# A change to a kernel

A Trainium2 kernel in raw Bass. Each change is traced through the code before it is run; then its result is given, and at the end why.

## The inputs

The reference program's inputs, by name, type and shape:

~~~text
x: float32 [3125, 128]
src: int32 [53125]
dst: int32 [53125]
edge_type_16: int32 [53125]
edge_type_32: int32 [53125]
L0_gnn_self_weight: float32 [128, 128]
L0_gnn_bases: float32 [2, 128, 128]
L0_gnn_base_weights: float32 [16, 2]
L1_gnn_basis: float32 [2, 4, 128, 128]
L1_gnn_comp: float32 [2, 32, 4]
L1_gnn_loop_w: float32 [2, 128, 128]
L1_gnn_bias: float32 [2, 128]
L2_gnn_W: float32 [128, 128]
L2_gnn_b: float32 [128]
L3_gnn_Wq: float32 [128, 128]
L3_gnn_bq: float32 [128]
L3_gnn_Wk: float32 [128, 128]
L3_gnn_bk: float32 [128]
L3_gnn_Wv: float32 [128, 128]
L3_gnn_bv: float32 [128]
~~~

## The kernel

This version passes the check below. Parts that the changes do not touch are left out, as marked.

~~~python
import math
from collections import namedtuple
from contextlib import ExitStack
import concourse.bass as bass
from concourse import mybir
F32 = mybir.dt.float32
BF16 = mybir.dt.bfloat16
F16 = mybir.dt.float16
I32 = mybir.dt.int32
ALU = mybir.AluOpType
ACT = mybir.ActivationFunctionType
AX_X = mybir.AxisListType.X
P = 128
# ... lines 14 to 16 left out
NT = 25
# ... lines 18 to 22 left out
HEADS, HD = 8, 16
# ... lines 24 to 27 left out
AGW = BMAX + W
# ... lines 29 to 51 left out
KB = 26
CB = EC // KB
TK = 3
TPARTS = math.ceil(KB / TK)
QC = 4
NQ = EC // QC
# ... lines 58 to 61 left out
KQ = KRING // QC
# ... lines 63 to 66 left out
AGA = BMAX + WA
T_ROW = KB * (P + 1)
T_FUT = T_ROW + KB * 2 * (CB + 1)
T_TAB = T_FUT + HEADS * (KB + 1)
# ... lines 71 to 76 left out
READY4 = [ready(t, QC * P) for t in range(NT)]
POST_AT = [math.ceil(r / 4) + 1 for r in READY4]
PAIR_READY = [READY[min(2 * p + 1, NT - 1)] for p in range(PAIRS)]
def room(b):
    done = sum((r + ZLAG // 2 <= b) or (b >= HALF and r <= HALF) for r in PAIR_READY[:PAIRS - 2])
# ... lines 82 to 92 left out
C_ID = 0
C_I = C_ID + P
# ... lines 95 to 102 left out
C_W = C_ROOM + NG
def constants():
# ... lines 105 to 107 left out
    c[:, C_ID:C_ID + P] = np.eye(P)
# ... lines 109 to 113 left out
    same_head = (r[:, None] % HEADS) == (r[None, :] % HEADS)
    c[:, C_SL:C_SL + P] = same_head & (r[:, None] // HEADS == CB - 1)
    c[:, C_SF:C_SF + P] = -1.0 * (same_head & (r[:, None] // HEADS == 0))
# ... lines 117 to 132 left out
def bc(ap, axis, n):
    ap = ap.unsqueeze(axis)
    return ap.broadcast_to([*ap.shape[:axis], n, *ap.shape[axis + 1:]])
Engines = namedtuple("Engines", "sync gpsimd tensor scalar vector")
def program(nc, a, out):
# ... lines 138 to 142 left out
    with ctx:
# ... lines 144 to 149 left out
        con = sb("con", [P, C_W])
# ... lines 151 to 154 left out
        XH = sb("XH", [P, 2 * NT, D])
# ... lines 156 to 158 left out
        cont = sb("cont", [P, KB])
        s_arr = [ctx.enter_context(nc.semaphore(f"s_arr{k}")) for k in range(GP)]
        with ExitStack() as mid:
            sums = sum_layers(nc, mid, a, d, con, dst_s, base4, n_f, ns_i, XH, idx, shared, cont, s_arr)
        att, wiped = attention(nc, ctx, out, d, con, dst_s, base4, ns_i, XH, idx, shared, cont, s_arr)
# ... lines 164 to 188 left out
def tables(shared):
    pen = shared[:, 0:T_ROW].rearrange("p (k e) -> p k e", k=KB)
    pen_r = shared[0:1, T_ROW:T_FUT].rearrange("p (k b c) -> p k b c", k=KB, b=2)
    pen_f = shared[0:1, T_FUT:T_TAB].rearrange("p (h k) -> p h k", h=HEADS)
    tab = shared[:, T_TAB:T_W].rearrange("p (s f) -> p s f", f=4)
    return pen, pen_r, pen_f, tab
def sum_layers(nc, ctx, a, d, con, dst_s, base4, n_f, ns_i, XH, idx, shared, cont, s_arr):
# ... lines 196 to 201 left out
    ident = con[:, C_ID:C_ID + P]
    ones_row = con[0:1, C_ONE:C_ONE + P]
    iota = con[:, C_I:C_I + W]
    agg = sb("agg", [P, 4, AGW])
# ... lines 206 to 229 left out
    S = sb("S", [P, SRING * GR, 4 * W])
# ... lines 231 to 239 left out
    spread = sb("spread", [CB, CB, HEADS], BF16)
# ... lines 241 to 277 left out
    typ_b = agg[0:NSTEP, 2, 0:1024].bitcast(BF16).rearrange("p (f e) -> p f e", f=4)
    pick_b = agg[0:NSTEP, 2, 1024:1024 + NSTEP // 4 * P // 2].bitcast(BF16)
    oht = agg[:, 2, 1024 + NSTEP // 4 * P // 2:1536 + NSTEP // 4 * P // 2].bitcast(BF16).rearrange(
        "p (k e) -> p k e", k=2)
    pick = agg[0:NSTEP, 3, 0:NSTEP // 4 * P]
    runs_flat = agg[:].rearrange("p b n -> p (b n)")[0:CB, 2 * AGW:2 * AGW + KB * (P + 2)].bitcast(I32)
    runs = runs_flat.rearrange("p (k e) -> p k e", k=KB)
    steps = runs_flat.bitcast(F32).rearrange("p (k e) -> p k e", k=KB)
    jump_at = 2 * AGW + KB * (P + 2)
    jumps = agg[:].rearrange("p b n -> p (b n)")[0:CB, jump_at:jump_at + KB * (P + 1) // 2].bitcast(BF16).rearrange(
        "p (k e) -> p k e", k=KB)
    ends = agg[0:1, 0, 0:2 * (EC + 1)].bitcast(I32).rearrange("p (b c) -> p b c", b=2)
    eq_r = agg[0:1, 1, 0:2 * EC].rearrange("p (b c) -> p b c", b=2)
    eq_f = agg[0:1, 1, 2 * EC:2 * EC + KB]
    bends = agg[:, 1, 2 * EC + KB:2 * EC + 3 * KB].bitcast(I32).rearrange("p (b k) -> p b k", b=2)
# ... lines 293 to 298 left out
    s_idx, s_dst, s_typ, s_con, s_ww, s_b = (sem(f"s_{k}") for k in ("idx", "dst", "typ", "con", "ww", "b"))
# ... lines 300 to 367 left out
    def sync(sp):
# ... lines 369 to 386 left out
        def store_pair(l, p):
            here, there = pair_place(p)
            sp.wait_ge(s_bad, pair_adds(l, p))
            if (n := sum(q % 2 == 1 and q < p for q in pairs_of(l))) > 0:
# ... lines 391 to 398 left out
        def sums_body(l):
# ... lines 400 to 414 left out
            for k in range(2):
                if (n := sum(p % 2 == k for p in pairs_of(l))) > 0:
# ... lines 417 to 451 left out
    def gpsimd(pool):
# ... lines 453 to 467 left out
        def post_body():
# ... lines 469 to 473 left out
            for n in range(TPARTS):
                ks = slice(n * TK, min((n + 1) * TK, KB))
# ... lines 476 to 492 left out
    def tensor(pe):
# ... lines 494 to 536 left out
        def transposed(l, t, coefs):
# ... lines 538 to 543 left out
            pe.transpose(p_xt[:, 0:D], l.x_in[:, t, :], ident).then_inc(s_xtr, 1)
        def product(l, t):
# ... lines 546 to 550 left out
            for b in range(l.nb):
                pe.matmul(p_o[:, 0:D], agg[:, b, rows], l.weights[b], start=(b == 0), stop=False)
# ... lines 553 to 601 left out
        def last_transposed(u):
# ... lines 603 to 605 left out
            for j in range(min(2, NT - 2 * u)):
                last = pe.transpose(p_xt[:, j * D:(j + 1) * D], XA[:, 2 * u + j, :], ident)
            last.then_inc(s_xtr, 1)
        def table_rows(n):
            ks = slice(n * TK, min((n + 1) * TK, KB))
# ... lines 611 to 650 left out
    def scalar(act, wiped):
        act.dma_start(con[:], a["con"]).then_inc(s_con, 16)
# ... lines 653 to 678 left out
        def deviation(t):
# ... lines 680 to 682 left out
            act.activation(std[:, t % 2, :], mv[:, t % 2, 1:2], ACT.Sqrt, bias=con[:, C_EPS:C_EPS + 1],
                           scale=1.0).then_inc(s_std, 1)
        def deviations(u):
# ... lines 686 to 690 left out
            act.activation(std[:, two, 0], mv[:, two, 1], ACT.Sqrt, bias=con[:, C_EPS:C_EPS + 1], scale=1.0).then_inc(s_std, 1)
# ... lines 692 to 696 left out
        def wipe(k):
            for ap in wiped:
                n = ap.shape[1]
                act.activation(ap[:, k * n // DUOS:(k + 1) * n // DUOS],
                               bc(con[:, C_ONE:C_ONE + 1], 2, (k + 1) * n // DUOS - k * n // DUOS)[:, 0], ACT.Copy,
                               scale=0.0).then_inc(s_wipe, 1)
        def chunk_tables(n):
            ks = slice(n * TK, min((n + 1) * TK, KB))
# ... lines 705 to 712 left out
        def sums_body(l):
            if l.n == 2:
                act.wait_ge(s_it, 9)
                act.activation(agg[:].rearrange("p b n -> p (b n)"), agg[:].rearrange("p b n -> p (b n)"), ACT.Copy,
# ... lines 717 to 739 left out
        act.activation(b_q, b_q, ACT.Copy, scale=float(HD) ** -0.5).then_inc(s_bq, 1)
        act.activation(agg[:].rearrange("p b n -> p (b n)"), bc(con[:, C_ONE:C_ONE + 1], 2, 4 * AGW)[:, 0], ACT.Copy,
# ... lines 742 to 746 left out
    def vector(dve):
        dve.memset(work[:, 0:w_1], 0.0).then_inc(s_part, 1)
        dve.memset(agg[:, 0:2, :], 0.0).then_inc(s_part, 1)
        dve.wait_ge(s_dst, 48)
        dve.tensor_tensor(rel_0[:].rearrange("p (g k) -> p g k", k=GR), dst_s[:].rearrange("p (g k) -> p g k", k=GR),
                          bc(base_b[:], 2, GR), ALU.subtract).then_inc(s_prep, 1)
        dve.tensor_tensor(span_r[:, 0], last_b, base_b[:], ALU.subtract).then_inc(s_prep, 1)
        dve.wait_ge(s_prep, 2)
        dve.tensor_scalar(span_r[:, 1], span_r[:, 0], 683.0, None, ALU.mult).then_inc(s_np, 1)
        dve.wait_ge(s_con, 16)
        dve.tensor_tensor(late_r, base_b[:], con[:, C_LIM:C_LIM + NG], ALU.is_lt).then_inc(s_np, 1)
# ... lines 758 to 773 left out
        dve.tensor_copy(spread[:], bc(con[0:CB, C_ID:C_ID + CB], 2, HEADS))
# ... lines 775 to 785 left out
        dve.tensor_tensor(full_r, base_b[:], con[:, C_ROOM:C_ROOM + NG], ALU.is_gt).then_inc(s_fl, 1)
        dve.tensor_tensor(runs_r, firsts[:, 0:EC], lasts[:, 1:EC + 1], ALU.is_equal).then_inc(s_fl, 1)
        dve.tensor_scalar(neg_f, npass_f, -1.0, None, ALU.mult)
# ... lines 789 to 798 left out
        dve.tensor_scalar(f_ok, f_no, -1.0, 1.0, ALU.mult, ALU.add).then_inc(s_fl, 1)
        dve.scalar_tensor_tensor(npf[:, N_IT:N_IT + 1], f_no, 1.0, npass_f, ALU.add, ALU.mult).then_inc(s_fl, 1)
        dve.wait_ge(s_fl, 8)
        dve.tensor_copy(np_i[:, 1:2], npf[0:1, N_IT:N_IT + 1])
        dve.tensor_scalar(np_i[:, 2:3], npf[0:1, N_BAD:N_BAD + 1], float(NT), None, ALU.mult).then_inc(s_fl, 1)
# ... lines 804 to 808 left out
        dve.scalar_tensor_tensor(key_f[:], high_i, float(W), rel_0[:], ALU.mult, ALU.add).then_inc(s_part, 1)
        dve.tensor_copy(lo_f[:], low_i).then_inc(s_part, 1)
        dve.wait_ge(s_part, 7)
        n_w, sweeps = n_f[:, 2:3], con[:, C_I:C_I + NSW]
# ... lines 813 to 815 left out
        dve.tensor_tensor(late4[:], base4[:], con[:, C_LIM4:C_LIM4 + NQ], ALU.is_lt).then_inc(s_n4, 1)
        dve.wait_ge(s_n4, 2)
        dve.tensor_scalar(span4[:, 1], span4[:, 0], 410.0, None, ALU.mult).then_inc(s_n4, 1)
# ... lines 819 to 828 left out
        dve.scalar_tensor_tensor(n_f[:, 3:4], n_f[:, 3:4], 1.0, n_w, ALU.add, ALU.mult).then_inc(s_n4, 1)
# ... lines 830 to 832 left out
        dve.tensor_scalar(width, sweeps, float(WA), None, ALU.mult).then_inc(s_tb, 1)
        dve.wait_ge(s_tb, 2)
        dve.tensor_scalar(back, later, n_w, -float(WA), ALU.mult, ALU.mult).then_inc(s_tb, 1)
        dve.scalar_tensor_tensor(tab[:, :, 1], later, float(NP), width, ALU.mult, ALU.max)
        dve.tensor_scalar(tab[:, :, 2], sweeps, n_w, None, ALU.not_equal)
        dve.tensor_scalar(tab[:, :, 3], later, -1.0, -LOW, ALU.add, ALU.mult)
        dve.wait_ge(s_tb, 3)
        dve.scalar_tensor_tensor(tab[:, :, 0], width, 1.0, back, ALU.mult, ALU.add).then_inc(s_tb, 1)
# ... lines 841 to 844 left out
        def coef_eq(s):
# ... lines 846 to 848 left out
            dve.tensor_scalar(oht[:, s % 2, :], p_a[:], con[:, C_REL:C_REL + 1], None,
                              ALU.is_equal).then_inc(s_eq, 1)
        def factors(l, g):
# ... lines 852 to 857 left out
            for k in range(GR):
                c = c0 + k
                last = dve.scalar_tensor_tensor(S[:, slot + k, 0:l.nb * W].rearrange("p (b w) -> p b w", w=W),
                                                bc(iota, 1, l.nb), rel[:, c:c + 1],
                                                bc(coef[:, c, l.f0:l.f0 + l.nb], 2, W), ALU.is_equal, ALU.mult)
            last.then_inc(s_S, 1)
        def add(l, g):
# ... lines 865 to 870 left out
            elif l.n == 2:
                dve.wait_ge(s_keep, 1)
            elif l.n == 1:
                dve.wait_ge(s_clr, 1)
            dve.wait_ge(s_mm, g + 1)
            place = agg[:, 0:l.nb, bass.ds(off, W)]
# ... lines 877 to 898 left out
        def pair_events(l, i):
            for n, p in enumerate(pairs_of(l)):
                if i == pair_slot(l, p) and p % 2 == 1:
                    k = sum(q % 2 == 1 for q in pairs_of(l)[:n])
# ... lines 903 to 908 left out
                if i == pair_slot(l, p) + ZLAG and p < PAIRS - 2:
                    dve.wait_ge(s_ast[p % 2], 16 * sum(q % 2 == p % 2 for q in pairs_of(l)[:n + 1]))
# ... lines 911 to 913 left out
        def residual(l, t):
            if t == 0:
                dve.wait_ge(s_xin, 16 if l.n == 0 else 16 * NT)
            if l.kind == "tanh_res":
                dve.wait_ge(s_tanh, t + 1)
                dve.scalar_tensor_tensor(y[:, t % 2, :], act_o[:, t % 2, :], M1, XA[:, t, :], ALU.mult,
# ... lines 920 to 936 left out
        def normalise(t):
            dve.wait_ge(s_rs, t + 1)
            dve.tensor_scalar(XA[:, t, :], y[:, t % 2, :], mv[:, t % 2, 0:1], rstd[:, t % 2, :], ALU.subtract,
                              ALU.mult).then_inc(s_done, 1)
        def split(t, step, values, n, after):
# ... lines 942 to 949 left out
            elif step == 2:
                ins = dve.tensor_copy(row[:, 1, :], r[:, 0])
            elif step == 3:
# ... lines 953 to 965 left out
        def iteration_start():
# ... lines 967 to 969 left out
            dve.tensor_scalar(GOF, Z, float(NP), float(NP), ALU.mult, ALU.add).then_inc(s_it, 1)
            dve.wait_ge(s_it, 3)
            dve.tensor_scalar(idx2[:], idx[:], GOF, None, ALU.add).then_inc(s_it, 1)
            dve.scalar_tensor_tensor(PAS, Z, neg_f, itc[:], ALU.mult, ALU.add).then_inc(s_it, 1)
            dve.tensor_scalar(offs_i[:, 0:1], Z[0:1], 2.0 * NP, None, ALU.mult).then_inc(s_it, 1)
            dve.tensor_scalar(offs_i[:, 1:2], Z[0:1], float(NP), 2.0 * NP, ALU.mult, ALU.add).then_inc(s_it, 1)
            dve.wait_ge(s_it, 5)
            dve.tensor_scalar(SHIFT, PAS, float(W), None, ALU.mult).then_inc(s_it, 1)
# ... lines 978 to 983 left out
            dve.tensor_scalar(four, four, M1, None, ALU.mult).then_inc(s_it, 1)
            dve.tensor_scalar(wz[:], w_lin[:], Z, None, ALU.mult).then_inc(s_it, 1)
            dve.tensor_scalar(bz[:], b_rows[:, 2 * D:3 * D], Z[0:1], None, ALU.mult).then_inc(s_it, 1)
            dve.tensor_scalar(w_loop[:, 1, :], w_loop[:, 1, :], M1, None, ALU.mult).then_inc(s_it, 1)
# ... lines 988 to 990 left out
            dve.scalar_tensor_tensor(w_b, w_b, M1, wz[:], ALU.mult, ALU.add).then_inc(s_it, 1)
            dve.scalar_tensor_tensor(b_b, b_b, M1[0:1], bz[:], ALU.mult, ALU.add).then_inc(s_it, 1)
# ... lines 993 to 1027 left out
        def row_tables(n):
# ... lines 1029 to 1032 left out
            elif n == 1:
                ins = dve.tensor_tensor(eq_r[:, 0], ends[:, 0, 0:EC], ends[:, 0, 1:EC + 1], ALU.is_equal)
            elif n == 2:
                ins = dve.tensor_tensor(eq_r[:, 1], ends[:, 1, 0:EC], ends[:, 1, 1:EC + 1], ALU.is_equal)
            elif n == 3:
                ins = dve.tensor_tensor(eq_f, ends[:, 1, 0:EC:CB], ends[:, 1, CB:EC + 1:CB], ALU.is_equal)
            elif n == 4:
                dve.wait_ge(s_row, 4)
                ins = dve.tensor_scalar(pen_r[:, :, 0, 1:CB + 1], eq_r[:, 0].rearrange("p (k c) -> p k c", c=CB), -1.0,
                                        -LOW, ALU.add, ALU.mult)
            elif n == 5:
                ins = dve.tensor_scalar(pen_r[:, :, 1, 0:CB], eq_r[:, 1].rearrange("p (k c) -> p k c", c=CB), -1.0,
                                        -LOW, ALU.add, ALU.mult)
            else:
                ins = dve.tensor_scalar(pen_f[:, :, 0:KB], bc(eq_f, 1, HEADS), -1.0, -LOW, ALU.add, ALU.mult)
            ins.then_inc(s_row, 1)
        def last_front(u):
# ... lines 1050 to 1055 left out
            dve.tensor_tensor(y[:, two, :], p_g[:, u % 3, 0:n * D].rearrange("p (t d) -> p t d", d=D), bc(b_lin, 1, n),
# ... lines 1057 to 1067 left out
        def last_back(u, aside):
# ... lines 1069 to 1073 left out
            for j in range(n):
                t, k = 2 * u + j, two.start + j
                last = dve.tensor_scalar(XH[:, t:t + NT + 1, :][:, bass.ds(aside, 1), :].rearrange("p a d -> p (a d)"),
                                         y[:, k, :], mv[:, k, 0:1], rstd[:, k, :], ALU.subtract, ALU.mult)
            last.then_inc(s_done, 1)
        def keys_values(u):
# ... lines 1080 to 1083 left out
            dve.tensor_tensor(kv_s[:, u % 3, 0:n, :], p_d[:, u % 3, 0:n * 2 * D].rearrange("p (t d) -> p t d", t=n),
                              bc(b_kv, 1, n), ALU.add).then_inc(s_kv, 1)
        def scaled(g):
# ... lines 1087 to 1090 left out
            dve.scalar_tensor_tensor(q_f[:, g % 3, 0:n, :], p_d[:, (DUOS + g) % 3, 0:n * D].rearrange("p (t d) -> p t d", d=D),
                                     float(HD) ** -0.5, bc(b_q, 1, n), ALU.mult, ALU.add).then_inc(s_q[0], 1)
# ... lines 1093 to 1112 left out
                for k in (1, 2):
                    if 0 <= i - k < QGROUPS:
                        rest(i - k, k)
        def pass_close():
            dve.reg_add(turn, turn, 1)
            dve.wait_ge(s_end, dve.snap(turn, min_val=1, max_val=1000) * 4)
            dve.nop(nofuse=True)
            dve.sem_clear(per_pass)
            dve.sem_inc(s_go, 1)
        for l in L[0:2]:
            dve.tensor_copy(rel[:], rel_0[:]).then_inc(s_lay, 1)
            dve.tensor_copy(base_w[:], base_b[0:1, :]).then_inc(s_lay, 1)
            dve.wait_ge(s_lay, 2 + 2 * l.n)
            with dve.Fori(0, npass):
                sums_body(l)
                dve.wait_ge(s_it, 2)
                dve.wait_ge(s_bad, 2 * HALF)
                pass_close()
        with dve.Fori(0, iterations(dve)):
            iteration_start()
            sums_body(L[2])
            dve.wait_ge(s_da, len(DENSE))
            pass_close()
        gathered = dve.alloc_register("gathered_dve")
        dve.reg_mov(gathered, turn)
        post_body()
        pass_close()
        return gathered
    return Engines(sync, gpsimd, tensor, scalar, vector)
def attention(nc, ctx, out, d, con, dst_s, base4, ns_i, XH, idx, shared, cont, s_arr):
    def sb(name, shape, dt=F32):
        return ctx.enter_context(nc.sbuf_tensor(name, shape, dt))
    def psum(name, shape):
        return ctx.enter_context(nc.psum_tensor(name, shape, F32))
    def sem(name):
        return ctx.enter_context(nc.semaphore(name))
    ident = con[:, C_ID:C_ID + P]
    iota = con[:, C_I:C_I + WA]
    one = con[0:1, C_ONE:C_ONE + 1]
    pen, pen_r, pen_f, tab = tables(shared)
    G = sb("G2", [P, KRING, 2 * D])
    agg = sb("agg2", [P, 2, AGA])
    SC = sb("SC", [P, EC, HEADS])
    cur = sb("cur", [P, 4])
    q_off = sb("q_off", [1, NQ], I32)
    base_w = sb("base_w2", [1, NQ], I32)
    rel = sb("rel2", [P, EC])
    idb = sb("idb", [P, P], BF16)
    oh1 = sb("oh1", [P, OH1, CB, WA])
    ohn = sb("ohn", [P, 2, CB, QR * WA], BF16)
    oht = sb("oht2", [QR * WA, QRING, QC * P], BF16)
    QW = sb("QW", [QR * WA, QRING, D], BF16)
    x3, prod = XH[:, 0:NT], XH[:, NT:NT + CB]
    hs = sb("hs", [P, CB, HEADS])
    FB = sb("FB", [P, 2, P])
    R0 = sb("R0", [1, 2, HEADS, CB + 1])
    R1 = sb("R1", [1, 2, HEADS, CB + 1])
    R2 = sb("R2", [1, 2, P])
    pen_b = sb("pen_b", [1, 2, 2, HEADS, CB + 1])
    RB = sb("RB", [1, HEADS, KB + 1])
    fut = sb("fut", [1, 2, HEADS, KB + 1])
    ic = sb("ic", [P, 2])
    M = sb("M", [P, 2, P])
    Dt = sb("Dt", [P, P])
    pT = sb("pT", [P, P])
    ps = sb("ps", [P, 2, CB, HEADS])
    al = sb("al", [P, 2])
    PV = sb("PV", [P, VRING, QC, D])
    zt = sb("zt", [P, 2, HEADS])
    zr = sb("zr", [P, 2, HEADS])
    ot = XH[:, NT + CB:NT + CB + 2]
    y = XH[:, NT + CB + 2:NT + CB + 4]
    bn6 = sb("bn62", [P, 2, 6])
    mv = sb("mv2", [P, 2, 2])
    std = sb("std2", [P, 2, 1])
    rstd = sb("rstd2", [P, 2, 1])
    o_s = XH[:, NT + CB + 4:NT + CB + 4 + OR]
    p_oh = psum("p_oh", [P, QC * P])
    p_qe = psum("p_qe", [P, 2, QC * D])
    p_sT = psum("p_sT", [P, 512])
    p_sm = psum("p_sm", [P, 512])
    p_bk = psum("p_bk", [P, 512])
    p_w = psum("p_w", [P, 2, 512])
    X_COL, X_DIF, X_OUT = 256, 258, 128
    s_lay, s_keep = sem("s_lay2"), sem("s_keep")
    s_oh1, s_ohn, s_oh, s_ohc, s_qe, s_prod, s_tree, s_sc, s_sT = (
        sem(f"a_{k}") for k in ("oh1", "ohn", "oh", "ohc", "qe", "prod", "tree", "sc", "sT"))
    s_fb, s_rows, s_r0, s_pen, s_scan, s_carry, s_r2, s_cols, s_ic, s_fb2, s_m, s_d = (
        sem(f"a_{k}") for k in ("fb", "rows", "r0", "pen", "scan", "carry", "r2", "cols", "ic", "fb2", "m", "d"))
    s_ex, s_bk, s_ps, s_df, s_a1, s_al, s_rsc, s_pv, s_mm, s_add = (
        sem(f"a_{k}") for k in ("ex", "bk", "ps", "df", "a1", "al", "rsc", "pv", "mm", "add"))
    s_z1, s_z2, s_ot, s_po, s_y, s_bs, s_ba, s_std, s_rs, s_done = (
        sem(f"a_{k}") for k in ("z1", "z2", "ot", "po", "y", "bs", "ba", "std", "rs", "done"))
    s_qw = [sem(f"s_qw{k}") for k in range(QRING)]
    s_os = [sem(f"s_os{k}") for k in range(OR)]
# ... lines 1208 to 1219 stand in the diff
    DVE_STEPS = range(-2, KB + 3)
    def passes(eng, ns, turn, body):
        with eng.Fori(0, ns):
            body()
            eng.reg_add(turn, turn, 1)
            eng.sem_inc(s_end, 1)
            eng.wait_ge(s_go, eng.snap(turn, min_val=1, max_val=1000))
            eng.nop(nofuse=True)
    def flat(ap):
        return ap.rearrange("p h c -> p (h c)")
    def sync(sp):
        turn = sp.alloc_register("turn2_sp")
        sp.reg_mov(turn, 0)
        ns = sp.value_load(ns_i[0:1, 0:1], min_val=1, max_val=NSW)
        regs = [sp.alloc_register(f"qoff{k}") for k in range(QRING)]
        def window(q):
            if q % QRING == 0:
                sp.load(regs, q_off[0:1, q:q + QRING])
            off = sp.snap(regs[q % QRING], min_val=0, max_val=NP)
            if q >= QRING:
                sp.wait_ge(s_qe, q - QRING + 1)
            sp.dma_start(QW[:, q % QRING, :], d["q"][bass.ds(off, WA), :].rearrange("n (s d) -> (n s) d", s=QR)).then_inc(s_qw[q % QRING], 16)
        def store(t):
            rows = min(N - t * P, P)
            sp.wait_ge(s_done, t + 1)
            sp.dma_start(out[t * P:t * P + rows, :], o_s[0:rows, t % OR, :]).then_inc(s_os[t % OR], 16)
        def body():
            sp.wait_ge(s_lay, 2)
            for k in range(-2, KB + 3):
                if batch(k + 2):
                    for j in range(4):
                        window((k + 2) * 4 + j)
                for t in in_step(k - 1):
                    store(t)
            for k in range(OR):
                sp.wait_ge(s_os[k], 16 * len(range(k, NT, OR)))
        passes(sp, ns, turn, body)
    def gpsimd(pool):
        turn = pool.alloc_register("turn2_pool")
        pool.reg_mov(turn, 0)
        ns = pool.value_load(ns_i[0:1, 0:1], min_val=1, max_val=NSW)
        def body():
            for c in range(EC):
                if c >= KRING and c % (2 * QC) == 0:
                    pool.wait_ge(s_pv, (c - KRING) // QC + 2)
                pool.indirect_dma_start(G[:, c % KRING, :], None, d["kv"],
                                        bass.IndirectOffsetOnAxis(ap=idx[:, c:c + 1], axis=0)
                                        ).then_inc(s_arr[c // QC % KQ], 16)
        passes(pool, ns, turn, body)
    def tensor(pe):
        turn = pe.alloc_register("turn2_pe")
        pe.reg_mov(turn, 0)
        ns = pe.value_load(ns_i[0:1, 0:1], min_val=1, max_val=NSW)
        pe.wait_ge(s_pp, 1)
        for j in range(2):
            pe.matmul(p_w[:, j, :], SC[0:1, 0:CB, :].rearrange("p c h -> p (c h)"),
                      SC[0:1, 0:4 * CB, :].rearrange("p c h -> p (c h)"), start=True, stop=True)
        def one_hot_rows(q):
            k, j = q // 4, q % 4
            pe.wait_ge(s_ohn, q + 1)
            if q > 0:
                pe.wait_ge(s_ohc, q)
            for c in range(QC):
                last = pe.matmul(p_oh[0:QR * WA, c * P:(c + 1) * P], ohn[:, k % 2, j * QC + c, :], idb[:],
                                 start=True, stop=True)
            last.then_inc(s_oh, 1)
        def queries(q):
            pe.wait_ge(s_ohc, q + 1)
            pe.wait_ge(s_qw[q % QRING], 16 * (q // QRING + 1))
            if q >= 2:
                pe.wait_ge(s_prod, q - 1)
            for c in range(QC):
                last = pe.matmul(p_qe[:, q % 2, c * D:(c + 1) * D], oht[:, q % QRING, c * P:(c + 1) * P],
                                 QW[:, q % QRING, :], start=True, stop=True)
            last.then_inc(s_qe, 1)
        def rows(k):
            pe.wait_ge(s_fb, k + 1)
            pe.matmul(p_sm[0:1, 0:P], FB[:, 0, P - 1:P], ident, start=True, stop=True)
            pe.matmul(p_sm[0:1, P:2 * P], FB[:, 1, 0:1], ident, start=True, stop=True).then_inc(s_rows, 1)
        def columns(k):
            pe.wait_ge(s_r2, k + 1)
            pe.matmul(p_sm[:, X_COL:X_COL + 1], R2[0:1, 0, :], one, start=True, stop=True)
            pe.matmul(p_sm[:, X_COL + 1:X_COL + 2], R2[0:1, 1, :], one, start=True,
                      stop=True).then_inc(s_cols, 1)
        def difference(k):
            pe.wait_ge(s_m, k + 1)
            pe.matmul(p_sm[:, X_DIF:X_DIF + 1], con[:, C_SL:C_SL + P], M[:, (k - 1) % 2, P - 1:P], start=True,
                      stop=False)
            pe.matmul(p_sm[:, X_DIF:X_DIF + 1], con[:, C_SF:C_SF + P], M[:, k % 2, 0:1], start=False,
                      stop=True).then_inc(s_df, 1)
        def weights_back(k):
# ... lines 1311 to 1318 stand in the diff
            pe.wait_ge(s_pv, q + 1)
            pe.wait_ge(s_oh1, q + 1)
            if q >= 2:
                pe.wait_ge(s_add, q - 1)
            for c in range(QC):
                pe.matmul(p_w[:, q % 2, 0:WA], PV[:, q % VRING, c, :], oh1[:, k % OH1, j * QC + c, :], start=(c == 0),
                          stop=(c == QC - 1))
            for c in range(QC):
                last = pe.matmul(p_w[0:HEADS, q % 2, WA:2 * WA], ps[:, k % 2, j * QC + c, :],
                                 oh1[:, k % OH1, j * QC + c, :], start=(c == 0), stop=(c == QC - 1))
            last.then_inc(s_mm, 1)
        def scores_t(k):
            pe.wait_ge(s_sc, k + 1)
            pe.transpose(p_sT[:, 0:P], SC[:, k * CB:(k + 1) * CB, :].rearrange("p c h -> p (c h)"),
                         ident).then_inc(s_sT, 1)
# ... lines 1334 to 1347 stand in the diff
                now, mid, old, nxt = batch(k), batch(k - 1), batch(k - 2), batch(k + 1)
                if old:
                    window_sums(4 * k - 8)
                if mid:
                    scores_t(k - 1)
                if now:
                    queries(4 * k)
                if old:
                    window_sums(4 * k - 7)
                if now:
                    queries(4 * k + 1)
                if mid:
                    rows(k - 1)
                if old:
                    window_sums(4 * k - 6)
                if now:
                    queries(4 * k + 2)
                if mid:
                    columns(k - 1)
                if nxt:
                    one_hot_rows(4 * k + 4)
                if old:
                    window_sums(4 * k - 5)
                if nxt:
                    one_hot_rows(4 * k + 5)
                if mid:
                    weights_back(k - 1)
                    if k > 1:
                        difference(k - 1)
                if now:
                    queries(4 * k + 3)
                if nxt:
                    one_hot_rows(4 * k + 6)
                    one_hot_rows(4 * k + 7)
                for t in in_step(k):
                    output_t(t)
        passes(pe, ns, turn, body)
    def scalar(act):
        act.preload_act_table(ACT.Exp)
        act.wait_ge(s_pp, 1)
        turn = act.alloc_register("turn2_act")
        act.reg_mov(turn, 0)
        ns = act.value_load(ns_i[0:1, 0:1], min_val=1, max_val=NSW)
        def thrice(q):
            k, j = q // 4, q % 4
            act.wait_ge(s_oh1, q + 1)
            if k >= 2:
                act.wait_ge(s_oh, 4 * (k - 1))
            chunks = slice(j * QC, (j + 1) * QC)
            act.activation(ohn[:, k % 2, chunks].rearrange("p c (w s) -> p c w s", s=QR),
                           bc(oh1[:, k % OH1, chunks], 3, QR), ACT.Copy).then_inc(s_ohn, 1)
        def one_hot_copy(q):
            act.wait_ge(s_oh, q + 1)
            if q >= QRING:
                act.wait_ge(s_qe, q - QRING + 1)
            act.activation(oht[:, q % QRING, :], p_oh[0:QR * WA, :], ACT.Copy).then_inc(s_ohc, 1)
        def rows_copy(k):
            act.wait_ge(s_rows, k + 1)
            act.activation(R0[0:1, 0, :, 1:CB + 1], p_sm[0:1, 0:P].rearrange("p (c h) -> p h c", h=HEADS), ACT.Copy)
            act.activation(R0[0:1, 1, :, 0:CB], p_sm[0:1, P:2 * P].rearrange("p (c h) -> p h c", h=HEADS),
                           ACT.Copy).then_inc(s_r0, 1)
        def penalties(k):
            if k >= 2:
                act.wait_ge(s_scan, k - 1)
            act.activation(pen_b[0:1, k % 2], bc(pen_r[0:1, k], 2, HEADS), ACT.Copy).then_inc(s_pen, 1)
        def rows_ordered(k):
            act.wait_ge(s_scan, k + 1)
            act.activation(R2[0:1, 0].rearrange("p (c h) -> p h c", h=HEADS), R1[0:1, 0, :, 0:CB], ACT.Copy)
            act.activation(R2[0:1, 1].rearrange("p (c h) -> p h c", h=HEADS), R1[0:1, 1, :, 1:CB + 1],
                           ACT.Copy).then_inc(s_r2, 1)
        def columns_copy(k):
            act.wait_ge(s_cols, k + 1)
            act.activation(ic[:], p_sm[:, X_COL:X_COL + 2], ACT.Copy).then_inc(s_ic, 1)
        def weights(k):
            act.wait_ge(s_d, k + 1)
            act.activation(pT[:], Dt[:], ACT.Exp).then_inc(s_ex, 1)
        def weights_copy(k):
            act.wait_ge(s_bk, k + 1)
            if k >= 2:
                act.wait_ge(s_mm, 4 * (k - 1))
            act.activation(ps[:, k % 2].rearrange("p c h -> p (c h)"), p_bk[:, 0:P], ACT.Copy).then_inc(s_ps, 1)
# ... lines 1429 to 1431 left out
        def deviation(t):
# ... lines 1433 to 1435 left out
            act.activation(std[:, t % 2, :], mv[:, t % 2, 1:2], ACT.Sqrt, bias=con[:, C_EPS:C_EPS + 1],
                           scale=1.0).then_inc(s_std, 1)
        def body():
            act.wait_ge(s_lay, 1)
            act.activation(agg[:], agg[:], ACT.Copy, scale=cur[:, 2:3]).then_inc(s_keep, 1)
# ... lines 1441 to 1468 left out
    def vector(dve, turn_sums):
        dve.tensor_copy(idb[:], ident)
        dve.memset(RB[:], LOW).then_inc(s_pp, 1)
        dve.wait_ge(s_pp, 1)
        turn = dve.alloc_register("turn2_dve")
        dve.reg_mov(turn, 0)
        ns = dve.value_load(ns_i[0:1, 0:1], min_val=1, max_val=NSW)
        add_regs = [dve.alloc_register(f"place{k}") for k in range(QRING)]
        first_reg = [dve.alloc_register(f"first{k}") for k in range(QRING)]
        def sweep_start():
            at = dve.snap(turn, min_val=0, max_val=NSW - 1)
            dve.tensor_copy(cur[:], tab[:, bass.ds(at, 1), :].rearrange("p a b -> p (a b)")).then_inc(s_lay, 1)
            dve.wait_ge(s_lay, 1)
            dve.tensor_scalar(q_off[:], base4[0:1, :], cur[0:1, 1:2], float(NP), ALU.add, ALU.min).then_inc(s_lay, 1)
            dve.tensor_scalar(base_w[:], base4[0:1, :], cur[0:1, 0:1], float(BMAX), ALU.add,
                              ALU.min).then_inc(s_lay, 1)
            dve.scalar_tensor_tensor(rel[:].rearrange("p (q c) -> p q c", c=QC),
                                     dst_s[:].rearrange("p (q c) -> p q c", c=QC), cur[:, 0:1],
                                     bc(base4[:], 2, QC), ALU.subtract, ALU.subtract).then_inc(s_lay, 1)
            dve.tensor_tensor_scan(flat(fut[0:1, 0])[:, ::-1], flat(pen_f)[:, ::-1], flat(RB[:])[:, ::-1], LOW,
                                   ALU.add, ALU.max).then_inc(s_lay, 1)
            dve.memset(R0[0:1, 0, :, 0], LOW).then_inc(s_lay, 1)
            dve.wait_ge(s_lay, 5)
            dve.tensor_scalar(fut[:, 1], fut[:, 0], cur[0:1, 3:4], None, ALU.add).then_inc(s_lay, 1)
            dve.wait_ge(s_lay, 7)
            dve.tensor_copy(R0[0:1, 1, :, CB], fut[0:1, 1, :, 1]).then_inc(s_lay, 1)
            dve.wait_ge(s_lay, 8)
        def one_hots(k):
            if k >= OH1:
                dve.wait_ge(s_mm, 4 * (k - OH1 + 1))
                dve.wait_ge(s_ohn, 4 * (k - OH1 + 1))
            for j in range(4):
                c = k * CB + j * QC
                dve.tensor_tensor(oh1[:, k % OH1, j * QC:(j + 1) * QC, :], bc(iota, 1, QC),
                                  bc(rel[:, c:c + QC], 2, WA), ALU.is_equal).then_inc(s_oh1, 1)
        def products(q, landed):
            j, slot = q % 4, q * QC % KRING
            dve.wait_ge(s_qe, q + 1)
            dve.wait_ge(s_arr[q % KQ], landed[q % KQ >= NQ % KQ] + 16 * QC * (q // KQ + 1))
            dve.tensor_tensor(prod[:, j * QC:(j + 1) * QC, :], p_qe[:, q % 2].rearrange("p (c d) -> p c d", d=D),
                              G[:, slot:slot + QC, 0:D], ALU.mult).then_inc(s_prod, 1)
        def head_part(q):
            j = q % 4
            dve.wait_ge(s_prod, q + 1)
            dve.tensor_reduce(hs[:, j * QC:(j + 1) * QC, :],
                              prod[:, j * QC:(j + 1) * QC, :].rearrange("p c (d h) -> p c h d", h=HEADS), AX_X,
                              ALU.add).then_inc(s_tree, 1)
        def head_sums(k):
            dve.wait_ge(s_tree, 4 * k + 4)
            here = SC[:, k * CB:(k + 1) * CB, :]
            dve.tensor_tensor(here, here, hs[:], ALU.add).then_inc(s_sc, 1)
        def scans(k, start, end):
            s = p_sT[:, 0:P]
            dve.tensor_tensor_scan(FB[:, 0, :], pen[:, k, 0:P], s, start, ALU.add, ALU.max)
            return dve.tensor_tensor_scan(FB[:, 1, ::-1], pen[:, k, 1:P + 1][:, ::-1], s[:, ::-1], end, ALU.add,
                                          ALU.max)
        def chunk_max(k):
            dve.wait_ge(s_sT, k + 1)
            scans(k, LOW, LOW).then_inc(s_fb, 1)
        def row_max(k):
            dve.wait_ge(s_r0, k + 1)
            if k > 0:
                dve.wait_ge(s_carry, k)
            dve.wait_ge(s_pen, k + 1)
            edge = pen_b[0:1, k % 2]
            dve.tensor_tensor_scan(flat(R1[0:1, 0]), flat(edge[:, 0]), flat(R0[0:1, 0]), LOW, ALU.add, ALU.max)
            dve.tensor_tensor_scan(flat(R1[0:1, 1])[:, ::-1], flat(edge[:, 1])[:, ::-1], flat(R0[0:1, 1])[:, ::-1],
                                   LOW, ALU.add, ALU.max).then_inc(s_scan, 1)
            dve.wait_ge(s_scan, k + 1)
            last = dve.tensor_copy(RB[0:1, :, k], R1[0:1, 1, :, 0])
            if k + 1 < KB:
                dve.tensor_copy(R0[0:1, 0, :, 0], R1[0:1, 0, :, CB])
                last = dve.tensor_copy(R0[0:1, 1, :, CB], fut[0:1, 1, :, k + 2])
            last.then_inc(s_carry, 1)
        def segment_max(k):
            dve.wait_ge(s_ic, k + 1)
            scans(k, ic[:, 0:1], ic[:, 1:2]).then_inc(s_fb2, 1)
            dve.wait_ge(s_fb2, k + 1)
            dve.tensor_tensor(M[:, k % 2, :], FB[:, 0, :], FB[:, 1, :], ALU.max).then_inc(s_m, 1)
            dve.wait_ge(s_m, k + 1)
            dve.tensor_tensor(Dt[:], p_sT[:, 0:P], M[:, k % 2, :], ALU.subtract).then_inc(s_d, 1)
        def fade_log(k):
            dve.wait_ge(s_df, k)
            dve.tensor_scalar(al[:, 0:1], p_sm[:, X_DIF:X_DIF + 1], 0.0, cont[:, k:k + 1], ALU.min,
                              ALU.mult).then_inc(s_a1, 1)
        def values(q):
            k, j, slot = q // 4, q % 4, q * QC % KRING
            dve.wait_ge(s_ps, k + 1)
            if q >= VRING:
# ... lines 1558 to 1564 stand in the diff
                dve.load(first_reg[0:n], base4[0:1, 4 * k:4 * (k + n):4])
            off = dve.snap(first_reg[(k - 1) % QRING], min_val=0, max_val=BMAX)
            dve.wait_ge(s_al, k)
            dve.wait_ge(s_add, 4 * k)
            place = agg[:, 0:2, bass.ds(off, 1)]
            dve.tensor_scalar(place, place, al[:, 1:2], None, ALU.mult).then_inc(s_rsc, 1)
        def add(q):
            k, j = q // 4, q % 4
            if q % QRING == 0:
                dve.load(add_regs, base_w[0:1, q:q + QRING])
            off = dve.snap(add_regs[q % QRING], min_val=0, max_val=BMAX)
            if k > 0 and j == 0:
                dve.wait_ge(s_rsc, k)
            if q > 0:
                dve.wait_ge(s_add, q)
            else:
                dve.wait_ge(s_keep, 1)
            dve.wait_ge(s_mm, q + 1)
            place = agg[:, 0:2, bass.ds(off, WA)]
            dve.tensor_tensor(place, place, p_w[:, q % 2, 0:2 * WA].rearrange("p (b w) -> p b w", w=WA),
                              ALU.add).then_inc(s_add, 1)
# ... lines 1586 to 1596 stand in the diff
            dve.wait_ge(s_y, t + 1)
            dve.bn_stats(bn6[:, t % 2, :], y[:, t % 2, :]).then_inc(s_bs, 1)
            dve.wait_ge(s_bs, t + 1)
            dve.bn_aggr(mv[:, t % 2, :], bn6[:, t % 2, :]).then_inc(s_ba, 1)
        def normalise(t):
            dve.wait_ge(s_std, t + 1)
            dve.reciprocal(rstd[:, t % 2, :], std[:, t % 2, :]).then_inc(s_rs, 1)
            dve.wait_ge(s_rs, t + 1)
            if t >= OR:
                dve.wait_ge(s_os[t % OR], 16 * (t // OR))
            dve.tensor_scalar(o_s[:, t % OR, :], y[:, t % 2, :], mv[:, t % 2, 0:1], rstd[:, t % 2, :], ALU.subtract,
                              ALU.mult).then_inc(s_done, 1)
        before = dve.snap(turn_sums, min_val=1, max_val=1000)
        with dve.Fori(0, ns):
            now_at = dve.snap(turn, min_val=0, max_val=1000)
            landed = [before * (16 * GR * len(range(k, NG, GP))) + now_at * (16 * QC * len(range(k, NQ, KQ)))
                      for k in (0, KQ - 1)]
            sweep_start()
            for k in DVE_STEPS:
                now, mid, old, nxt = batch(k), batch(k - 1), batch(k - 2), batch(k + 1)
                if mid:
                    products(4 * k - 1, landed)
                    head_part(4 * k - 1)
                    head_sums(k - 1)
                if old:
                    values(4 * k - 6)
                    if k > 2:
                        rescale(k - 2)
                    add(4 * k - 8)
                if now:
                    products(4 * k, landed)
                if mid:
                    chunk_max(k - 1)
                if now:
                    head_part(4 * k)
                for t in in_step(k - 1):
                    outputs(t)
                if mid:
                    row_max(k - 1)
                if batch(k + 2):
                    one_hots(k + 2)
                if old:
                    add(4 * k - 7)
                    values(4 * k - 5)
                if now:
                    products(4 * k + 1, landed)
                    head_part(4 * k + 1)
                if mid:
                    segment_max(k - 1)
                if old:
                    add(4 * k - 6)
                for t in in_step(k - 1):
                    normalise(t)
                if now:
                    products(4 * k + 2, landed)
                    head_part(4 * k + 2)
                if old:
                    add(4 * k - 5)
                if mid:
                    if k > 1:
                        fade_log(k - 1)
                    values(4 * k - 4)
                    values(4 * k - 3)
            dve.reg_add(turn, turn, 1)
            dve.wait_ge(s_end, dve.snap(turn, min_val=1, max_val=1000) * 4)
            dve.nop(nofuse=True)
            dve.sem_clear(per_sweep)
            dve.sem_inc(s_go, 1)
    wiped = (agg[:].rearrange("p b n -> p (b n)"), SC[:].rearrange("p c h -> p (c h)"))
    return Engines(sync, gpsimd, tensor, scalar, vector), wiped
def layout(i):
    import numpy as np
    f = lambda v: np.ascontiguousarray(np.asarray(v))
    edges = lambda v, fill: np.concatenate([f(v), np.full(EP - E, fill, np.int32)])
    chunks = lambda v: f(v.reshape(EC, P).T)
    steps = lambda v: v.reshape(NSTEP, 4, 2, P).transpose(0, 2, 1, 3).reshape(NSTEP // 4, 4, 2, 512)
    src = edges(i["src"], 0)
    ends = edges(i["dst"], N).reshape(NG, GR * P)
    flat = np.concatenate([[-1], edges(i["dst"], PAD_DST), [PAD_DST + 1]]).astype(np.int32)
    typ = np.stack([steps(edges(i["edge_type_16"], 0)), steps(edges(i["edge_type_32"], 0))], 2)
# ... lines 1677 to 1681 left out
    return {
# ... lines 1683 to 1689 left out
        "runs": f(flat[np.arange(EC)[:, None] * P + np.arange(P + 2)].reshape(KB, CB, P + 2).transpose(1, 0, 2)
                  ).reshape(CB, KB * (P + 2)),
# ... lines 1692 to 1698 left out
        "con": constants(),
# ... lines 1700 to 1721 left out
~~~

## The check

Each version is built for the chip and then run in the instruction-level simulator with its race detector on. The run must end, and the outputs must be finite and agree with the reference within bounds. A version can fail by a data race, a semaphore race, a deadlock, NaN or inf, wrong values, a read of memory that it has not written, or a refusal by the build. The simulator fills memory that was never written with NaN and refuses most reads of bytes that still belong to an earlier tile. The race detector takes semaphore waits and drains, with what follows from them, as order. Queue order serves between TensorE's matmuls and transposes, except in the row-tile case below; on another engine it does not order a compute instruction's write after an earlier compute instruction's read, whatever the distance. It also counts as data races, when nothing orders them, two engines on one PSUM bank and 32-partition quadrant, reads included; two matmuls from different row tiles of one tiling mode into one bank and quadrant; and two Pool instructions in which different Q7 cores both read or both write the same 16 partitions, the cores being counted from each operand's start partition. A wait on an engine's compute instruction covers its earlier compute instructions. Most reads of SBUF or PSUM bytes last written under another tensor's name are refused, padding included.

## Change 1, to the kernel above

~~~diff
--- before.py
+++ after.py
@@ -1208,12 +1208,8 @@
     per_sweep = range(s_lay.num, s_os[OR - 1].num + 1)
     s_pp = sem("s_pp")
     s_end, s_go = sem("s_end2"), sem("s_go2")
-    def p_po(t):
-        return p_bk if t < NT - 1 else p_sT
     def in_step(k):
         return [t for t in range(NT) if POST_AT[t] == k]
-    def posted_before(k):
-        return sum(POST_AT[t] < k for t in range(NT))
     def batch(k):
         return 0 <= k < KB
     STEPS = range(-1, KB + 3)
@@ -1311,8 +1307,7 @@
             pe.wait_ge(s_ex, k + 1)
             if k > 0:
                 pe.wait_ge(s_ps, k)
-            if (n := posted_before(k + 1)) > 0:
-                pe.wait_ge(s_ot, n)
+                pe.wait_ge(s_pv, 4 * k)
             pe.transpose(p_bk[:, 0:P], pT[:], ident).then_inc(s_bk, 1)
         def window_sums(q):
             k, j = q // 4, q % 4
@@ -1334,14 +1329,11 @@
         def output_t(t):
             nodes = slice(t * P, (t + 1) * P)
             pe.wait_ge(s_add, 4 * (POST_AT[t] - 1))
-            if t < NT - 1:
-                pe.wait_ge(s_ps, min(POST_AT[t], KB))
-                if t > 0:
-                    pe.wait_ge(s_ot, t)
-            else:
-                pe.wait_ge(s_d, KB)
-            pe.transpose(p_po(t)[:, X_OUT:X_OUT + P], agg[:, 0, nodes], ident)
-            pe.matmul(p_po(t)[:, X_OUT + P:X_OUT + P + HEADS], agg[0:HEADS, 1, nodes], con[0:HEADS, C_ID:C_ID + HEADS],
+            pe.wait_ge(s_d, min(POST_AT[t], KB))
+            if t > 0:
+                pe.wait_ge(s_ot, t)
+            pe.transpose(p_sT[:, X_OUT:X_OUT + P], agg[:, 0, nodes], ident)
+            pe.matmul(p_sT[:, X_OUT + P:X_OUT + P + HEADS], agg[0:HEADS, 1, nodes], con[0:HEADS, C_ID:C_ID + HEADS],
                       start=True, stop=True).then_inc(s_po, 1)
         def body():
             for k in STEPS:
@@ -1558,7 +1550,8 @@
                 dve.wait_ge(s_mm, q - VRING + 1)
             dve.tensor_tensor(PV[:, q % VRING].rearrange("p c (d h) -> p c d h", h=HEADS),
                               G[:, slot:slot + QC, D:2 * D].rearrange("p c (d h) -> p c d h", h=HEADS),
-                              bc(ps[:, k % 2, j * QC:(j + 1) * QC, :], 2, HD), ALU.mult).then_inc(s_pv, 1)
+                              bc(p_bk[:, j * QC * HEADS:(j + 1) * QC * HEADS].rearrange("p (c h) -> p c h", h=HEADS), 2, HD),
+                              ALU.mult).then_inc(s_pv, 1)
         def rescale(k):
             if (k - 1) % QRING == 0:
                 n = min(QRING, KB - k)
@@ -1586,11 +1579,11 @@
         def outputs(t):
             heads = lambda ap: ap.rearrange("p (d h) -> p d h", h=HEADS)
             dve.wait_ge(s_po, t + 1)
-            dve.tensor_scalar(zt[:, t % 2, :], p_po(t)[:, X_OUT + P:X_OUT + P + HEADS], 1e-30, None, ALU.max).then_inc(s_z1, 1)
+            dve.tensor_scalar(zt[:, t % 2, :], p_sT[:, X_OUT + P:X_OUT + P + HEADS], 1e-30, None, ALU.max).then_inc(s_z1, 1)
             dve.wait_ge(s_z1, t + 1)
             dve.reciprocal(zr[:, t % 2, :], zt[:, t % 2, :]).then_inc(s_z2, 1)
             dve.wait_ge(s_z2, t + 1)
-            dve.tensor_tensor(heads(ot[:, t % 2, :]), heads(p_po(t)[:, X_OUT:X_OUT + P]), bc(zr[:, t % 2, :], 1, HD),
+            dve.tensor_tensor(heads(ot[:, t % 2, :]), heads(p_sT[:, X_OUT:X_OUT + P]), bc(zr[:, t % 2, :], 1, HD),
                               ALU.mult).then_inc(s_ot, 1)
             dve.wait_ge(s_ot, t + 1)
             dve.tensor_tensor(y[:, t % 2, :], ot[:, t % 2, :], x3[:, t, :], ALU.add).then_inc(s_y, 1)
~~~

### Trace

**1. Inventory of the hunks.**
- Hunk 1 deletes `p_po` and `posted_before`.
- Hunk 2, `weights_back(k)`: drops the `s_ot` wait and adds `s_pv >= 4*k` for k > 0, before the transpose into `p_bk[:, 0:P]`.
- Hunk 3, `output_t(t)`: every tile goes to `p_sT[:, 128:264]`. The waits become `s_d >= min(POST_AT[t], KB)` and `s_ot >= t`; the `s_ps` wait goes.
- Hunk 4, `values(q)`: the weights operand moves from `ps` in SBUF to `p_bk` in PSUM.
- Hunk 5, `outputs(t)`: both PSUM reads come from `p_sT`.

**2. Deleted names.** Printed uses of `p_po` are in `output_t` and `outputs`, and of `posted_before` in `weights_back`; all are replaced. Lines 1429 to 1431 and 1441 to 1468 are left out and stand in ScalarE code, so they cannot be checked.

**3. Shape and legality of the new operand in `values`.** With P = 128 and HEADS = 8, CB is 16, and EC = 26*16 = 416. For j = 0..3 the slice is `p_bk[:, 32j:32j+32]`, viewed as [P, 4, 8]; `bc(.., 2, 16)` makes it [P, 4, 16, 8], the shape of PV and of G's half. `weights_copy` filled `ps` from `p_bk[:, 0:P]` in the same (c h) order, so the numbers are unchanged. The Trainium skill's PSUM page allows VectorE at most one tensor input from PSUM; the other input, G, is in SBUF and the output PV is in SBUF. The operand is legal.

**4. Are the `p_bk` bytes ready, and does ScalarE collide with VectorE?** Both engines now read this bank, and reads against reads count. For batch k, PE writes and increments `s_bk`; ScalarE waits `s_bk >= k+1`, copies, and increments `s_ps`; `values` begins with `dve.wait_ge(s_ps, k + 1)`. The ScalarE read has therefore completed before the first VectorE read. For k = 0, values(0..3) wait `s_ps >= 1`. For the next ScalarE copy, k = 1, `s_bk >= 2` is needed, which comes from weights_back(1), which waited `s_pv >= 4`, meaning values(0..3) are complete. At k = 25 the wait is `s_pv >= 100`, covering batch 24. The two readers and the writer form one chain.

**5. Can the new `s_pv` wait hang PE?** At PE step K, weights_back(K-1) waits `s_pv >= 4(K-1)`. Earlier in the same step `window_sums(4*K-5)` already executed `pe.wait_ge(s_pv, q + 1)`, which is 4K-4, the same value. At K = 2 both are 4; at K = 26 both are 100. The new wait holds nothing that was not held already. On VectorE, values(4K-5) precedes segment_max(K-1) and belongs to batch K-2, waiting only `s_ps >= K-1`, so it does not need weights_back(K-1); values(4K-4), which does, stands at the end of the step.

**6. Who still orders `ps`?** PE reads `ps[:, k % 2]` in `window_sums` after `s_pv >= q+1`; VectorE increments that after its wait on `s_ps`, so the ScalarE write is ordered through it. The reuse of `ps` two batches later keeps `act.wait_ge(s_mm, 4 * (k - 1))`. VectorE no longer reads `ps`, so no further guard is owed there.

**7. PE writing `p_sT` in `output_t` against VectorE's score reads.** At step K = POST_AT[t] <= 26 the wait is `s_d >= K`. `s_d` comes from `Dt` in segment_max(K-1), the last score read of batch K-1, and it covers the scans before it. For POST_AT 27 the wait is 26, the last batch. The next VectorE score read is chunk_max(K), which waits `s_sT >= K+1`; that transpose follows output_t on PE, where matmuls complete in program order. No score read overlaps the write.

**8. Does the next `scores_t` collide with `outputs(t)`?** At step K+1, scores_t(K) starts once head_sums(K) posts `s_sc = K+1`, and outputs(t) comes later in that VectorE step. Could they overlap in the bank? VectorE runs chunk_max(K) before outputs(t), and chunk_max waits `s_sT >= K+1`, so scores_t(K) has finished. It wrote columns 0:128, leaving 128:264 intact. A `start` clears bits, not data, by the PSUM page, and nothing accumulates across these groups. scores_t(K+1) needs `s_sc >= K+2`, issued by head_sums(K+1) in the following VectorE step; waiting on it covers outputs(t). For K = 26 no batch 26 exists, so neither scores_t nor chunk_max intervenes, and outputs relies on `s_po`.

**9. Tile against tile.** output_t(t) waits `s_ot >= t`, posted by the last PSUM read of outputs(t-1), after the `zt` read. Between them the bank has one user.

**10. Is a deadlock made by `s_ot` on the last tile?** The old code gave t = 24 no `s_ot` wait; now it needs 24, from outputs(23). `ready` is left out. If tiles 23 and 24 share step 27, PE waits in output_t(24) at step 27. VectorE's step 27 needs adds 100..103, whose window_sums precede output_t on PE. In step 28 neither mid nor old exists, so VectorE reaches outputs(23), waits only `s_po >= 24`, posts `s_ot = 24`, and PE proceeds; outputs(24) then gets `s_po = 25`. If tile 23 posts earlier, outputs(23) runs by VectorE step 27, also free of output_t(24).

A hang would need both tiles in one step at or before 26, where VectorE's add(4K-4) in step K+1 stands ahead of outputs(23). That would put the last tile complete before the last batch of a destination-sorted list; the deciding lines are unseen. For t up to 23 the `s_ot` wait is as in the passing version.

**11. Can `s_d` hang?** segment_max(K-1) needs rows, columns and scores_t of K-1, all earlier in PE step K. `s_d` follows outputs of earlier tiles in VectorE step K, and those have their `s_po`. It closes.

**12. Semaphores and sweep end.** `s_pv`, `s_d` and `s_ot` only count up and are inside `per_sweep`; they are cleared after `s_end` reaches four arrivals per sweep. Weights_back(0) of the next sweep starts after `s_go`, so prior `p_bk` reads are over.

**13. Weighing.** No printed line leaves an access unordered. The riskiest new access is VectorE reading `p_bk` in `values`, beside ScalarE's copy; `dve.wait_ge(s_ps, k + 1)` closes one side and `pe.wait_ge(s_pv, 4 * k)` the other. The remaining doubt is the unseen `ready` for the last tile. The forecast is that the version should pass.

Verdict before the run: it passes the check (chance of passing: 90 in 100).

### Result

The version passed the check. It also gave the right result on a Trainium2 chip.

## Why change 1 passed

A near version failed with a data race:

~~~text
PsumBankConflict: PSUM bank conflict (core 0): Activation READ(p_bk) and the earlier DVE READ(p_bk) both use PSUM bank 5, partitions 0-31, and nothing orders them: the earlier instruction is DVE instruction #4061 and engine Activation is only synchronized with DVE instructions through #4057.
Prior Instruction I-34836 : DVE TensorTensor wait:S[a_bk]>=1 out=[dt.float32@PV_set+512:[[1536, 128], [1, 512]]] in=[dt.float32@G2_set+1152:[[16384, 128], [256, 4], [1, 128]], dt.float32@p_bk_set+32:[[512, 128], [8, 4], [0, 16], [1, 8]]] op=AluOpType.mult  update:S[a_pv]++1
[cut]
~~~

From that version to this one (the hunks that bear on the fault; 4 others are left out):

~~~diff
--- before.py
+++ after.py
@@ -1549,5 +1546,5 @@
         def values(q):
             k, j, slot = q // 4, q % 4, q * QC % KRING
-            dve.wait_ge(s_bk, k + 1)
+            dve.wait_ge(s_ps, k + 1)
             if q >= VRING:
                 dve.wait_ge(s_mm, q - VRING + 1)
~~~

The easiest break is the bank that `values` now reads. ScalarE's `weights_copy` still reads `p_bk[:, 0:P]`, and under the stated check two engines on one bank and quadrant conflict even when both read. The PSUM skill page says the same: ScalarE-read with VectorE-read raises the error.

`dve.wait_ge(s_ps, k + 1)` keeps it right, since `s_ps` is incremented by that copy. The opposite direction, the next batch, is covered by `pe.wait_ge(s_pv, 4 * k)` before the transpose that posts `s_bk`; PE's earlier `window_sums` wait has already reached the same count.

The near version had `dve.wait_ge(s_bk, k + 1)` there, so both readers started on the same event. Its message shows this: DVE I-34836 waits `S[a_bk]>=1` and reads `p_bk_set+32`, which is values(1) of batch 0. The ScalarE read is not named by call; likely it is `weights_copy(0)`, because a later copy would need four increments of `s_pv`.

The output tiles in `p_sT` hold by `s_d` before the write, and by `chunk_max` waiting for `s_sT` before `outputs` reads.

The trace in hindsight. The forecast was right. Step 4 decided it: the copy's `s_ps` precedes every VectorE read of `p_bk`, and four `s_pv` increments precede batch 1's transpose. The near run fails exactly where that order is missing. Recounted: 4(K-1) equals 4K-4, giving 4 at K = 2 and 100 at K = 26; adds 100 to 103 in step 27; columns 128:264. Step 10 rested on the left-out `ready` and on an assumed destination order; the pass settles that the `s_ot` wait for tile 24 does not hang for this input. Step 2's doubt about left-out uses of the deleted names is settled too, since the version built.

To carry over. When an operand moves from an SBUF copy to the PSUM bank that another engine copies from, check that the new reader and the copy are ordered with each other (here by the reader's wait for the copy's own semaphore), not only each after the producer, and that the next producer write is ordered after the new reader.
